# A change to a kernel

A Trainium2 kernel in raw Bass. Each change is traced through the code before it is run; then its result is given, and at the end why.

## The kernel

This version passes the check below. Parts that the changes do not touch are left out, as marked.

~~~python
from contextlib import ExitStack
import concourse.bass as bass
from concourse import mybir
F32 = mybir.dt.float32
ALU = mybir.AluOpType
ACT = mybir.ActivationFunctionType
AX = mybir.AxisListType
P = 128
STRIDE = 4
HEADS = 8
EPS = 1e-5
EXPERTS = 6
# ... lines 13 to 15 left out
def build(nc, x, wq_t, wkv, proj_t, wqkv_t, wgate_t, wfinal_t, vecs, ident_in, masks_in,
          rw1, rb1, rw2, rb2, ew1, eb1, ew2, eb2, ew3, eb3, out):
    NB, C, LOC, N2 = x.shape
    CH = C // P
    PIX = LOC * N2
# ... lines 21 to 28 left out
    GPH = GROUPS // 2
# ... lines 30 to 33 left out
    def at(index, per, n):
        return index * per + n
    def wait(eng, sem, value):
        if not (isinstance(value, int) and value <= 0):
            eng.wait_ge(sem, value)
    class Steps:
        def __init__(self, eng, signal, per):
            self.eng, self.counted, self.per = eng, signal, per
        def start(self, index):
            self.index, self.n = index, 0
        def __call__(self, ins):
            self.n += 1
            ins.then_inc(self.counted, 1)
            self.eng.wait_ge(self.counted, at(self.index, self.per, self.n))
        def finish(self):
            assert self.n == self.per, self.n
    def layer_stats(dve, src, n, tmp, mean_var, step, signal):
        for l in range(n):
            last = dve.bn_stats(tmp[:, l, 0:6], src[:, l, :])
        step(last)
        diff, squares = tmp[:, 0:n, 6], tmp[:, 0:n, 7]
        dve.tensor_tensor(squares, tmp[:, 0:n, 2], tmp[:, 0:n, 5], ALU.add)
        step(dve.tensor_tensor(diff, tmp[:, 0:n, 1], tmp[:, 0:n, 4], ALU.subtract))
        dve.scalar_tensor_tensor(mean_var[:, :, 0], diff, 0.5, tmp[:, 0:n, 4], ALU.mult, ALU.add)
        step(dve.scalar_tensor_tensor(mean_var[:, :, 1], diff, C / 4.0, diff, ALU.mult, ALU.mult))
        step(dve.tensor_tensor(squares, squares, mean_var[:, :, 1], ALU.add))
        dve.tensor_scalar(mean_var[:, :, 1], squares, 1.0 / C, EPS, ALU.mult, ALU.add).then_inc(signal, 1)
    with ExitStack() as whole:
        def sem(name):
            return whole.enter_context(nc.semaphore(name))
# ... lines 64 to 96 left out
        banks = [whole.enter_context(nc.psum_tensor(f"bank{i}", [P, 512], F32)) for i in range(8)]
        def sb(stack, name, *shape):
            return stack.enter_context(nc.sbuf_tensor(name, [P, *shape], F32))
        ident = sb(whole, "ident", P)
        halves = sb(whole, "minus_half", 8)
        def halved(bank):
            return banks[bank][:, :].rearrange("p (a b) -> p a b", a=2)
        with ExitStack() as one:
            X = sb(one, "x_image", CH, PIX)
# ... lines 106 to 123 left out
            SM, E = sb(one, "scores_masked", GPQ, SH), sb(one, "scores", GROUPS, HEADS)
# ... lines 125 to 160 left out
            def _(sp):
                def load_quarter(t, q):
                    wait(sp, s_made, at(t, QUARTERS, q + 1 - QUARTERS))
                    wait(sp, feats_summed, at(t, QUARTERS, q + 1 - QUARTERS))
                    sp.dma_start(X[:, :, q * QP:(q + 1) * QP],
                                 x_img[t, :, :, q * QP:(q + 1) * QP]).then_inc(x_loaded[q], 16)
                def store_h1(a):
                    wait(sp, h1_ready, at(a, 1, 1))
                    sp.dma_start(h1_img[a], H1[:, :, :]).then_inc(h1_stored, 16)
# ... lines 170 to 177 left out
                for dst, src in setup:
                    sp.dma_start(dst, src).then_inc(setup_loads, 16)
# ... lines 180 to 196 left out
                sp.wait_ge(h1_stored, 16 * NB)
            SETUP_LOADS = 16 * (14 + len(VECS))
            @block.tensor
            def _(pe):
                mm = pe.matmul
# ... lines 202 to 218 left out
                for c in range(CH):
                    for m in range(CH):
                        pe.transpose(halved(4)[:, c, m * P:(m + 1) * P], wtmp[:, m, c * P:(c + 1) * P],
                                     ident[:, :]).then_inc(su_p, 1)
# ... lines 223 to 283 left out
                def turn_scores(t, u):
                    wait(pe, e_ready, at(t, 2, u + 1))
                    wait(pe, p_taken, at(t, 2, u))
                    pe.transpose(banks[4][:, 0:P], E[:, u * GPH:(u + 1) * GPH, :].rearrange("p g h -> p (g h)"),
                                 ident[:, :]).then_inc(e_turned, 1)
                def turn_probs(t, u):
                    wait(pe, p_ready, at(t, 2, u + 1))
                    pe.transpose(banks[4][:, 0:P], PE_[:, u, :, :].rearrange("p l n -> p (l n)"),
                                 ident[:, :]).then_inc(p_turned, 1)
# ... lines 293 to 320 left out
                def turn_tokens(a, src, ready, turned):
                    for c in range(CH):
                        for l in range(LH):
                            last = pe.transpose(halved(5)[:, c, l * P:(l + 1) * P], src[:, l, c * P:(c + 1) * P], ident[:, :])
                    last.then_inc(turned, 1)
                def turn_h0(a):
                    wait(pe, h0_ready, at(a, 1, 1))
                    wait(pe, u_var, at(a, 1, 0))
                    turn_tokens(a, H0, h0_ready, h_turned)
                def turn_n(a):
                    wait(pe, n_ready, at(a, 1, 1))
                    wait(pe, h_taken, at(a, 1, 1))
                    turn_tokens(a, NH, n_ready, n_turned)
                def rows_of(bank, w, first, src, made):
                    for m in range(CH):
                        for c in range(CH):
                            last = mm(halved(bank)[:, m, :], w[:, c, first + m * P:first + (m + 1) * P], src[:, c, :],
                                      start=(c == 0), stop=(c == CH - 1))
                    last.then_inc(made, 1)
                def tokens_of(bank, w, first, src, made):
                    for l in range(LH):
                        for c in range(CH):
                            last = mm(halved(bank)[:, l, :], src[:, c, l * P:(l + 1) * P], w[:, c, first:first + C],
                                      start=(c == 0), stop=(c == CH - 1))
                    last.then_inc(made, 1)
# ... lines 346 to 356 left out
                def attn_scores(a, h):
                    if h == 0:
                        wait(pe, ak_taken, at(a, CH, CH))
                    elif h == 1:
# ... lines 361 to 364 left out
                    for i in range(LH):
                        last = mm(halved(6 + h % 2)[:, i, :], QM[:, h, i * P:(i + 1) * P], K[:, h // HPC, :],
                                  start=True, stop=True)
                    last.then_inc(as_made, 1)
                def attn_out(a, m):
# ... lines 370 to 374 left out
                    for j in range(HPC):
                        for i in range(LH):
                            last = mm(banks[6 + m][:, 0:LOC], VS[:, i, m * HPC + j, :], EX[:, m * HPC + j, i, :],
# ... lines 378 to 426 left out
                with pe.Fori(2, NB - 1) as t:
# ... lines 428 to 431 left out
            def _(act):
                def copy(out, in_):
                    return act.activation(out, in_, ACT.Copy)
                act.wait_ge(setup_done, 1)
                def take_r(t):
                    wait(act, r_turned, at(t, 1, 1))
                    wait(act, rb_ready, at(t, 1, 0))
                    act.activation(RT[:, :, :], halved(2), ACT.Copy, scale=1.0 / N2).then_inc(r_taken, 1)
                def take_qn(t):
                    wait(act, qn_turned, at(t, 1, 1))
                    wait(act, q_made, at(t, 1, 0))
                    copy(QN[:, :, :], halved(3)).then_inc(qn_taken, 1)
                def take_q(t):
                    wait(act, q_made, at(t, 1, 1))
                    wait(act, g_made, at(t, HEADS, 0))
                    for m in range(CH):
                        act.activation(Q[:, m, :], halved(2)[:, m, :], ACT.Identity, bias=bq_col[:, m:m + 1],
                                       scale=1.0).then_inc(q_taken, 1)
                def take_g(t, i):
# ... lines 451 to 453 left out
                    copy(G[:, c, :, 2 * pair:2 * pair + 2].rearrange("p l h -> p h l"),
                         halved(i % 2)).then_inc(g_taken, 1)
                def take_xt(t, p):
# ... lines 457 to 460 left out
                    copy(XT[:, 2 * p:2 * p + 2, :], halved(p % 2)).then_inc(xt_taken, 1)
                def exp_scores(t, u):
                    wait(act, e_shifted, at(t, 2, u + 1))
                    act.activation(PE_[:, u, :, :], PE_[:, u, :, :], ACT.Exp).then_inc(e_exped, 1)
                def take_z(t, i):
# ... lines 466 to 468 left out
                    copy(Z[:, c, :, q * GPQ * LPG:(q + 1) * GPQ * LPG],
                         banks[i % 2][:, :].rearrange("p (l h) -> p h l", h=HEADS)).then_inc(z_taken, 1)
                def take_agg(t):
                    wait(act, agg_made, at(t, 1, 1))
                    wait(act, proj_made, at(t, 1, 0))
                    copy(AG[:, :, :], halved(4)).then_inc(agg_taken, 1)
                def take_h(a):
                    wait(act, h_turned, at(a, 1, 1))
                    wait(act, gate_made, at(a, 1, 0))
                    copy(HT[:, :, :], halved(5)).then_inc(h_taken, 1)
                def take_n(a):
                    wait(act, n_turned, at(a, 1, 1))
                    wait(act, av_made, at(a, 1, 0))
                    copy(NT[:, :, :], halved(5)).then_inc(n_taken, 1)
                def take_attn_q(a):
                    wait(act, aq_made, at(a, 1, 1))
                    for m in range(CH):
                        act.activation(AQ[:, m, :], halved(5)[:, m, :], ACT.Identity, bias=aq_bias[:, m:m + 1],
                                       scale=float(D) ** -0.5).then_inc(aq_taken, 1)
                def take_attn_k(a):
                    wait(act, ak_made, at(a, 1, 1))
                    for m in range(CH):
                        act.activation(K[:, m, :], halved(6)[:, m, :], ACT.Identity,
                                       bias=bk_col[:, m:m + 1]).then_inc(ak_taken, 1)
                def take_gate(a):
                    wait(act, gate_made, at(a, 1, 1))
                    wait(act, fin_made, at(a, 1, 0))
                    for m in range(CH):
                        act.activation(GT[:, m, :], halved(5)[:, m, :], ACT.Tanh, bias=gb_half[:, m:m + 1],
                                       scale=0.5).then_inc(gate_taken, 1)
                def exp_attn(a, h):
# ... lines 500 to 503 left out
                    for i in range(LH):
                        act.activation(EX[:, h, i, :], halved(6 + h % 2)[:, i, :], ACT.Exp, bias=nmax[:, h, i:i + 1],
# ... lines 506 to 540 left out
                with act.Fori(2, NB - 1) as t:
# ... lines 542 to 546 left out
            def _(dve):
# ... lines 548 to 555 left out
                dve.tensor_tensor(wtmp, raw_wv, row_b.unsqueeze(1).to_broadcast([P, CH, C]), ALU.mult).then_inc(su_v, 1)
                dve.wait_ge(su_v, 7)
                dve.tensor_reduce(bv_col[:, :, 0], wtmp, AX.X, ALU.add).then_inc(su_v, 1)
                dve.wait_ge(su_v, 8)
                for c in range(CH):
                    dve.tensor_scalar(bv_wide[:, c, :], ones, bv_col[:, c, :], None, ALU.mult).then_inc(su_v, 1)
                dve.tensor_tensor(beta_wide, vcol[:, BETA, :].unsqueeze(2).to_broadcast([P, CH, P]),
                                  ones.unsqueeze(1).to_broadcast([P, CH, P]), ALU.mult).then_inc(su_v, 1)
                n = 11
                for raw in (raw_wk, raw_wv):
                    if raw is raw_wv:
                        dve.wait_ge(su_v, n)
                    dve.tensor_tensor(wtmp if raw is raw_wv else raw_wk, raw,
                                      row_w.unsqueeze(1).to_broadcast([P, CH, C]), ALU.mult).then_inc(su_v, 1)
# ... lines 570 to 572 left out
                    dve.tensor_reduce(wmean[:, :, 0], dst, AX.X, ALU.add).then_inc(su_v, 1)
                    n += 1
                    dve.wait_ge(su_v, n)
                    dve.scalar_tensor_tensor(dst, wmean.to_broadcast([P, CH, C]), -1.0 / C, dst,
                                             ALU.mult, ALU.add).then_inc(su_v, 1)
                    n += 1
                assert n == 17
                dve.wait_ge(su_v, n)
                for h in range(HEADS):
                    dve.tensor_scalar(WKm[:, h, :], raw_wk[:, h // HPC, :], headmask[:, h % HPC:h % HPC + 1], None,
                                      ALU.mult).then_inc(su_v, 1)
                dve.tensor_scalar(gb_half[:, :], vcol[:, BGATE, :], 0.5, None, ALU.mult).then_inc(su_v, 1)
                dve.tensor_scalar(WF[:, :, :], WF[:, :, :], 0.5, None, ALU.mult).then_inc(su_v, 1)
                for c in range(CH):
                    dve.tensor_scalar(WQ[:, c, :], raw_wq[:, c, :], vcol[:, QW, c:c + 1], None, ALU.mult).then_inc(su_v, 1)
                    dve.tensor_scalar(WA[:, c, :], raw_wqkv[:, c, :], vcol[:, GAMMA, c:c + 1], None, ALU.mult).then_inc(su_v, 1)
                SU_P = 2 * CH + 4 * CH + 2 * CH + CH * CH
                dve.wait_ge(su_p, SU_P)
                dve.tensor_copy(bq_col[:, :], banks[0][:, 0:CH]).then_inc(su_v, 1)
                dve.tensor_scalar(aq_bias[:, :], banks[1][:, 0:CH], float(D) ** -0.5, None, ALU.mult).then_inc(su_v, 1)
                dve.tensor_copy(bk_col[:, :], banks[1][:, CH:2 * CH]).then_inc(su_v, 1)
                dve.tensor_copy(vb_row[:, :], banks[2][:, 0:C]).then_inc(su_v, 1)
                dve.tensor_tensor(pb_row[:, :], banks[3][:, 0:C], pb_raw, ALU.add).then_inc(su_v, 1)
                n += HEADS + 2 + 2 * CH + 5
                dve.wait_ge(su_v, n)
                for m in range(CH):
                    for j in range(HPC):
                        h = m * HPC + j
                        dve.tensor_copy(WVm[:, :, h, j * D:(j + 1) * D], halved(4)[:, :, h * D:(h + 1) * D]).then_inc(su_v, 1)
# ... lines 602 to 604 left out
                tstep, astep = Steps(dve, t_chain, T_LINKS), Steps(dve, a_chain, A_LINKS)
                rstep = Steps(dve, r_chain, 4)
                def sum_feats(t, q, c):
                    wait(dve, x_loaded[q], at(t, 16, 16))
                    wait(dve, r_turned, at(t, 1, 0))
                    ins = dve.tensor_reduce(R[:, c, q * LPQ:(q + 1) * LPQ], X[:, c, q * QP:(q + 1) * QP].rearrange(
                        "p (l n) -> p l n", n=N2), AX.X, ALU.add)
                    if c == CH - 1:
                        ins.then_inc(feats_summed, 1)
                def stats(src, n, mean_var, step, signal):
                    layer_stats(dve, src, n, bnt, mean_var, step, signal)
                def stats_r(t):
                    wait(dve, r_taken, at(t, 1, 1))
                    rstep.start(t)
                    stats(RT, LH, mv, rstep, r_var)
                    rstep.finish()
                def norm_q(t):
                    wait(dve, r_rstd, at(t, 1, 1))
                    for l in range(LH):
                        ins = dve.tensor_scalar(QNT[:, l, :], RT[:, l, :], mv[:, l, 0:1], rstd2[:, l:l + 1],
                                                ALU.subtract, ALU.mult)
# ... lines 626 to 630 left out
                def take_scores(t, q):
                    wait(dve, s_made, at(t, QUARTERS, q + 1))
                    dve.tensor_tensor(SM[:, :, :], banks[2 + q % 2][:, :].rearrange("p (g s) -> p g s", g=GPQ),
                                      pixmask[:, :].unsqueeze(1).to_broadcast([P, GPQ, SH]), ALU.mult).then_inc(s_taken, 1)
                    dve.wait_ge(s_taken, at(t, QUARTERS, q + 1))
                    tstep(dve.tensor_reduce(E[:, q * GPQ:(q + 1) * GPQ, :],
                                            SM[:, :, :].rearrange("p g (l h) -> p g h l", h=HEADS), AX.X, ALU.add))
                def by_head(u):
                    return RS[:, u * GPH:(u + 1) * GPH].unsqueeze(2).to_broadcast([P, GPH, HEADS])
                def scale_scores(t, u):
                    wait(dve, pix_rstd, at(t, QUARTERS, 2 * u + 2))
                    half = E[:, u * GPH:(u + 1) * GPH, :]
                    dve.tensor_tensor(half, half, by_head(u), ALU.mult).then_inc(e_ready, 1)
                def over_pixels(ap):
                    return ap.unsqueeze(2).to_broadcast([P, LPG, N2])
                def softmax_shift(t, u):
                    wait(dve, e_turned, at(t, 2, u + 1))
                    src = banks[4][:, 0:P].rearrange("p (l n) -> p l n", n=N2)
                    tstep(dve.tensor_reduce(mx[:, u, :], src, AX.X, ALU.max))
                    dve.tensor_tensor(PE_[:, u, :, :], src, over_pixels(mx[:, u, :]), ALU.subtract).then_inc(e_shifted, 1)
                def softmax_divide(t, u):
                    wait(dve, e_exped, at(t, 2, u + 1))
                    tstep(dve.tensor_reduce(den[:, u, :], PE_[:, u, :, :], AX.X, ALU.add))
                    tstep(dve.reciprocal(den[:, u, :], den[:, u, :]))
                    dve.tensor_tensor(PE_[:, u, :, :], PE_[:, u, :, :], over_pixels(den[:, u, :]), ALU.mult).then_inc(p_ready, 1)
                def take_probs(t, u):
                    wait(dve, p_turned, at(t, 2, u + 1))
                    wait(dve, p_spread, at(t, QUARTERS, 2 * u + 2 - QUARTERS))
                    dve.scalar_tensor_tensor(PR[:, u * GPH:(u + 1) * GPH, :], banks[4][:, 0:P].rearrange("p (g h) -> p g h", h=HEADS),
                                             float(C) ** 0.5, by_head(u), ALU.mult, ALU.mult).then_inc(p_taken, 1)
                def take_h0(t):
# ... lines 662 to 664 left out
                    dve.tensor_tensor(H0[:, :, :], halved(3), RTB[:, :, :], ALU.add).then_inc(h0_ready, 1)
                    dve.wait_ge(h0_ready, at(t, 1, 1))
                def norm_h0(a, t):
# ... lines 668 to 670 left out
                    for l in range(LH):
                        ins = dve.tensor_scalar(NH[:, l, :], H0[:, l, :], amv[:, l, 0:1], arstd[:, l:l + 1],
                                                ALU.subtract, ALU.mult)
                    ins.then_inc(n_ready, 1)
                def take_v(a):
                    wait(dve, av_made, at(a, 1, 1))
                    dve.tensor_tensor(V[:, :, :, :].rearrange("p l h d -> p l (h d)"), halved(7),
                                      vb_row[:, :].unsqueeze(1).to_broadcast([P, LH, C]), ALU.add).then_inc(av_taken, 1)
                def max_attn(a, h):
                    wait(dve, as_made, at(a, HEADS, h + 1))
                    dve.tensor_reduce(nmax[:, h, :], halved(6 + h % 2), AX.X, ALU.max, negate=True).then_inc(as_max, 1)
                def scale_v(a, m):
                    heads = slice(m * HPC, (m + 1) * HPC)
                    wait(dve, as_exped, at(a, HEADS * LH, (m + 1) * HPC * LH))
                    astep(dve.reciprocal(esum[:, heads, :], esum[:, heads, :]))
                    for j in range(HPC):
                        h = m * HPC + j
                        ins = dve.tensor_tensor(VS[:, :, h, j * D:(j + 1) * D], V[:, :, h, :],
                                                esum[:, h, :].unsqueeze(2).to_broadcast([P, LH, D]), ALU.mult)
                    ins.then_inc(vs_ready, 1)
                def gate_out(a, m):
# ... lines 692 to 694 left out
                    dve.scalar_tensor_tensor(O[:, m, :], GT[:, m, :], 1.0, banks[6 + m][:, 0:LOC],
                                             ALU.add, ALU.mult).then_inc(ao_taken, 1)
                def add_attn(a):
                    wait(dve, fin_made, at(a, 1, 1))
                    wait(dve, h0_twice, at(a, 1, 1))
                    astep(dve.tensor_tensor(U[:, :, :], halved(5), H2[:, :, :], ALU.add))
                    stats(U, LH, bmv, astep, u_var)
                def norm_u(a):
                    wait(dve, u_rstd, at(a, 1, 1))
                    wait(dve, h1_stored, at(a, 16, 0))
                    for l in range(LH):
                        ins = dve.tensor_scalar(H1[:, l, :], U[:, l, :], bmv[:, l, 0:1], brstd[:, l:l + 1],
                                                ALU.subtract, ALU.mult)
                    ins.then_inc(h1_ready, 1)
                def image(t, a, more=True):
# ... lines 710 to 750 left out
                    if T:
                        take_h0(t)
                        stats(H0, LH, amv, tstep, h0_var)
                        tstep.finish()
                    if B: astep.finish()
# ... lines 756 to 762 left out
                with dve.Fori(2, NB - 1) as t:
# ... lines 764 to 767 left out
            def _(pool):
                tstep = Steps(pool, pool_t_chain, 3 + 4 * QUARTERS)
# ... lines 770 to 775 left out
                def feats_bias(t):
                    wait(pool, h0_ready, at(t, 1, 0))
                    pool.tensor_tensor(RTB[:, :, :], RT[:, :, :], pb_row[:, :].unsqueeze(1).to_broadcast([P, LH, C]),
                                       ALU.add).then_inc(rb_ready, 1)
                def pixel_rstd(t, q):
# ... lines 781 to 785 left out
                    pool.tensor_tensor(diff, st[:, groups, 1], st[:, groups, 4], ALU.subtract)
                    tstep(pool.tensor_tensor(sq, st[:, groups, 2], st[:, groups, 5], ALU.add))
                    pool.tensor_tensor(sq, sq, c_eps[:, :], ALU.add)
                    tstep(pool.tensor_tensor(diff, diff, diff, ALU.mult))
                    tstep(pool.tensor_tensor(diff, diff, quarter_c[:, :], ALU.mult))
                    tstep(pool.tensor_tensor(sq, sq, diff, ALU.add))
                    root(RS[:, groups], sq, pix_rstd)
                def spread(t, q):
# ... lines 794 to 797 left out
                    pool.tensor_tensor(A[:, g, :, :], PR[:, g, :].unsqueeze(2).to_broadcast([P, GPQ, LPG, HEADS]),
                                       pixmask[:, :].rearrange("p (l h) -> p l h", h=HEADS).unsqueeze(1).to_broadcast(
                                           [P, GPQ, LPG, HEADS]), ALU.mult).then_inc(p_spread, 1)
                def mask_q(a):
                    wait(pool, aq_taken, at(a, CH, CH))
                    wait(pool, as_made, at(a, HEADS, 0))
                    for h in range(HEADS):
                        pool.tensor_tensor(QM[:, h, :], AQ[:, h // HPC, :], headmask[:, h % HPC:h % HPC + 1].to_broadcast([P, LOC]),
                                           ALU.mult).then_inc(qm_ready, 1)
                def h0_parts(t):
# ... lines 808 to 811 left out
                    for l in range(LH):
                        tstep(pool.tensor_tensor(H2[:, l, :], H0[:, l, :], H0[:, l, :], ALU.add))
                    for l in range(LH):
                        ins = pool.tensor_tensor(H2[:, l, :], H2[:, l, :], bf_row[:, :], ALU.add)
                        if l < LH - 1:
                            tstep(ins)
                    ins.then_inc(h0_twice, 1)
                def u_root(a):
                    wait(pool, u_var, at(a, 1, 1))
                    wait(pool, h1_ready, at(a, 1, 0))
                    root(brstd[:, :], bmv[:, :, 1], u_rstd)
                def image(t, a, more=True):
                    T, B = t is not None, a is not None
                    if B: mask_q(a)
                    if T:
                        tstep.start(t)
                        feats_bias(t)
                        for q in range(QUARTERS):
                            pixel_rstd(t, q)
                        spread(t, 0)
                        spread(t, 1)
                        spread(t, 2)
                        spread(t, 3)
                        if more: feats_rstd(t + 1)
                    if B: u_root(a)
                    if T:
                        h0_parts(t)
                        tstep.finish()
                feats_rstd(0)
                image(0, None)
                image(1, 0)
                with pool.Fori(2, NB - 1) as t:
                    image(t, t - 1)
                image(NB - 1, NB - 2, more=False)
                image(None, NB - 1)
        TOK = 512
# ... lines 848 to 863 stand in the diff
            B3 = two.enter_context(nc.sbuf_tensor("expert_b3", [E6, C], F32))
            RW1, RW2 = sb(two, "router_w1", CH, P), sb(two, "router_w2", E6)
# ... lines 866 to 874 stand in the diff
            A1, A2 = sb(two, "hidden1", CH, TOK), sb(two, "hidden2", CH, TOK)
            ACC = sb(two, "combined", TT, C)
            fst, fmv, frstd = sb(two, "bn_ffn", TT, 8), sb(two, "mean_var_ffn", TT, 2), sb(two, "rstd_ffn", TT)
# ... lines 878 to 884 stand in the diff
                def load_tokens(i, slot):
                    wait(sp, f_var, at(i, 1, -1))
# ... lines 887 to 896 stand in the diff
                                     (RB1[:, :], rb1.rearrange("(p o) -> p o", o=1))):
# ... lines 898 to 907 stand in the diff
                with sp.Fori(1, CHUNKS // 2) as j:
                    for k in range(2):
                        load_tokens(2 * j + k, k)
                        store(2 * j + k - 2)
                store(CHUNKS - 2)
                store(CHUNKS - 1)
                sp.wait_ge(out_stored, 16 * CHUNKS)
            @block.tensor
# ... lines 916 to 1043 stand in the diff
                        if m == 0:
# ... lines 1045 to 1093 stand in the diff
                    pool.wait_ge(f_var, at(i, 1, 1))
                    wait(pool, f_ready, at(i, 1, 0))
                    pool.tensor_tensor(frstd[:, :], fmv[:, :, 1], halves[:, 0:TT], ALU.pow).then_inc(f_rstd, 1)
                chunk(0)
                with pool.Fori(1, CHUNKS) as i:
                    chunk(i)
def kernel(**inputs):
    import numpy as np
    import concourse.bacc as bacc
    from concourse.bass_utils import run_bass_kernel_spmd
    arrays, aps = prepare(inputs, np, bacc)
    nc = aps.pop("nc")
    build(nc, **aps)
    r = run_bass_kernel_spmd(nc, [arrays], core_ids=[0])
    return r.results[0]["out_dram"]
def prepare(inputs, np, bacc):
    def t(name):
        return np.ascontiguousarray(np.asarray(inputs[name]).T)
    def a(name):
        return np.ascontiguousarray(inputs[name])
    x = a("x")
    n, c, h, w = x.shape
    x = np.ascontiguousarray(x.reshape(n, c, h // STRIDE, STRIDE, w // STRIDE, STRIDE).transpose(0, 1, 2, 4, 3, 5)).reshape(
        n, c, -1, STRIDE ** 2)
    p = np.arange(P)
    sh = (np.arange(64) // HEADS)[None, :] == (p // STRIDE ** 2)[:, None]
    hm = np.arange(4)[None, :] == (p // 32)[:, None]
    before = np.broadcast_to((np.arange(EXPERTS)[None, :] < np.arange(EXPERTS)[:, None]).ravel(), (P, EXPERTS ** 2))
    data = {
        "x": x, "wq_t": t("L0_tok_Wq"), "wkv": a("L0_tok_Wkv"), "proj_t": t("L0_tok_proj_w"),
# ... lines 1124 to 1126 left out
        "rw1": a("L0_ffn_router_w1"), "rb1": a("L0_ffn_router_b1"), "rw2": a("L0_ffn_router_w2"), "rb2": a("L0_ffn_router_b2"),
        "ew1": a("L0_ffn_expert_w1"), "eb1": a("L0_ffn_expert_b1"), "ew2": a("L0_ffn_expert_w2"), "eb2": a("L0_ffn_expert_b2"),
        "ew3": a("L0_ffn_expert_w3"), "eb3": a("L0_ffn_expert_b3"),
# ... lines 1130 to 1137 left out
~~~

## The check

Each version is built for the chip and then run in the instruction-level simulator with its race detector on. The run must end, and the outputs must be finite and agree with the reference within bounds. A version can fail by a data race, a semaphore race, a deadlock, NaN or inf, wrong values, a read of memory that it has not written, or a refusal by the build. The simulator fills memory that was never written with NaN and refuses most reads of bytes that still belong to an earlier tile.

## Change 1, to the kernel above

~~~diff
--- before.py
+++ after.py
@@ -848,16 +848,17 @@
         TT = TOK // P
         CHUNKS = NB * LOC // TOK
         E6 = EXPERTS
-        STAGES = E6 + 2
-        w_loads, tok_loaded, out_stored = sem("expert_weights_loaded"), [sem(f"tok_loaded{i}") for i in range(2)], sem("out_stored")
+        E_L = E6 * CH
+        w_loads, expert_loaded = sem("ffn_biases_loaded"), [sem(f"expert{e}_loaded") for e in range(E6)]
+        tok_loaded, out_stored = [sem(f"tok_loaded{i}") for i in range(2)], sem("out_stored")
         m_turned, m_taken = sem("m_turned"), sem("m_taken")
-        rh_made, rh_taken, logits_made, logits_taken = sem("rh_made"), sem("rh_taken"), sem("logits_made"), sem("logits_taken")
+        rh_made, rh_taken, logits_made = sem("rh_made"), sem("rh_taken"), sem("logits_made")
         rt_shifted, rt_exped = sem("router_shifted"), sem("router_exped")
         wt_ready, wt_turned, wt_taken, b3_made = sem("route_ready"), sem("route_turned"), sem("route_taken"), sem("b3_made")
         l1_made, l1_taken, l2_made, l2_taken = sem("l1_made"), sem("l1_taken"), sem("l2_made"), sem("l2_taken")
         l3_made, l3_taken = sem("l3_made"), sem("l3_taken")
         f_var, f_rstd, f_ready = sem("f_var"), sem("f_rstd"), sem("f_ready")
-        f_chain = sem("ffn_vector_steps")
+        route_chain, weigh_chain, norm_chain = sem("route_steps"), sem("weigh_steps"), sem("norm_steps")
         with ExitStack() as two:
             W1, W2, W3 = (sb(two, f"expert_w{n}", E6, CH, C) for n in (1, 2, 3))
             B1, B2 = sb(two, "expert_b1", E6, CH), sb(two, "expert_b2", E6, CH)
@@ -866,9 +867,10 @@
             RB1, RB2 = sb(two, "router_b1", 1), sb(two, "router_b2", E6)
             before = sb(two, "expert_before", E6, E6)
             HTOK = sb(two, "tokens", 2, TT, C)
-            HC = sb(two, "tokens_turned", CH, TOK)
+            HC = sb(two, "tokens_turned", 2, CH, TOK)
             RH = sb(two, "router_hidden", TOK)
-            LG, PB_, PX = sb(two, "logits", TT, E6), sb(two, "probs", TT, E6), sb(two, "weights_top2", TT, E6)
+            LG, PB_, EL = sb(two, "logits", TT, E6), sb(two, "probs", TT, E6), sb(two, "router_exp", TT, E6)
+            PX = sb(two, "weights_top2", 2, TT, E6)
             l_mx, l_den = sb(two, "logit_max", TT), sb(two, "weight_sum", TT)
             gt, eq, rank = sb(two, "larger", TT, E6, E6), sb(two, "equal_before", TT, E6, E6), sb(two, "rank", TT, E6)
             WTT = two.enter_context(nc.sbuf_tensor("weights_turned", [E6, TT, P], F32))
@@ -878,7 +880,9 @@
             OUT = sb(two, "out_tokens", TT, C)
             tok_view = h1_dram.rearrange("(i k p) c -> i p k c", k=TT, p=P)
             out_view = out.rearrange("b l c -> (b l) c").rearrange("(i k p) c -> i p k c", k=TT, p=P)
-            WLOADS = 3 * E6 + 10
+            WLOADS = 10
+            PAIRS2 = CHUNKS // 2
+            assert PAIRS2 >= 2
             block = two.enter_context(nc.Block())
             @block.sync
             def _(sp):
@@ -887,10 +891,8 @@
                     sp.dma_start(HTOK[:, slot, :, :], tok_view[i]).then_inc(tok_loaded[slot], 16)
                 sp.wait_ge(h1_stored, 16 * NB)
                 load_tokens(0, 0)
-                for e in range(E6):
-                    for W, w in ((W1, ew1), (W2, ew2), (W3, ew3)):
-                        sp.dma_start(W[:, e, :, :], w[e].rearrange("(c p) n -> p c n", p=P)).then_inc(w_loads, 16)
-                load_tokens(1, 1)
+                sp.dma_start(RW1[:, :, :], rw1.rearrange("(c p) n -> p c n", p=P)).then_inc(w_loads, 16)
+                sp.dma_start(RW2[:, :], rw2).then_inc(w_loads, 16)
                 with nc.allow_non_contiguous_dma(reason="biases, once"):
                     for dst, src in ((B1[:, :, 0], eb1[:, 0:P].rearrange("e p -> p e")), (B1[:, :, 1], eb1[:, P:C].rearrange("e p -> p e")),
                                      (B2[:, :, 0], eb2[:, 0:P].rearrange("e p -> p e")), (B2[:, :, 1], eb2[:, P:C].rearrange("e p -> p e")),
@@ -898,10 +900,12 @@
                         sp.dma_start(dst, src, allow_slow_non_contiguous=True).then_inc(w_loads, 16)
                 sp.dma_start(RB2[:, :], rb2.partition_broadcast(P)).then_inc(w_loads, 16)
                 sp.dma_start(B3[:, :], eb3).then_inc(w_loads, 16)
-                sp.dma_start(RW1[:, :, :], rw1.rearrange("(c p) n -> p c n", p=P)).then_inc(w_loads, 16)
-                sp.dma_start(RW2[:, :], rw2).then_inc(w_loads, 16)
                 sp.dma_start(before[:, :, :], masks_in[:, SH + HPC:SH + HPC + E6 * E6].rearrange(
                     "p (a b) -> p a b", a=E6)).then_inc(w_loads, 16)
+                for e in range(E6):
+                    for W, w in ((W1, ew1), (W2, ew2), (W3, ew3)):
+                        sp.dma_start(W[:, e, :, :], w[e].rearrange("(c p) n -> p c n", p=P)).then_inc(expert_loaded[e], 16)
+                load_tokens(1, 1)
                 def store(i):
                     wait(sp, f_ready, at(i, 1, 1))
                     sp.dma_start(out_view[i], OUT[:, :, :]).then_inc(out_stored, 16)
@@ -916,128 +920,163 @@
             def _(pe):
                 mm = pe.matmul
                 pe.wait_ge(w_loads, 16 * WLOADS)
-                def router(i, half, slot):
-                    pe.wait_ge(tok_loaded[slot], at(half, 16, 16))
-                    for c in range(CH):
-                        wait(pe, m_taken, at(i, CH, c))
-                        for k in range(TT):
-                            last = pe.transpose(banks[6][:, k * P:(k + 1) * P], HTOK[:, slot, k, c * P:(c + 1) * P], ident[:, :])
-                        last.then_inc(m_turned, 1)
+                def turn_tokens(i, half, slot, c):
+                    if c == 0:
+                        pe.wait_ge(tok_loaded[slot], at(half, 16, 16))
+                    wait(pe, m_taken, at(i, CH, c))
+                    for k in range(TT):
+                        last = pe.transpose(banks[6][:, k * P:(k + 1) * P], HTOK[:, slot, k, c * P:(c + 1) * P], ident[:, :])
+                    last.then_inc(m_turned, 1)
+                def router(i, slot):
                     pe.wait_ge(m_taken, at(i, CH, CH))
                     wait(pe, wt_taken, at(i, 1, 0))
                     for c in range(CH):
-                        last = mm(banks[7][:, :], RW1[:, c, :], HC[:, c, :], start=(c == 0), stop=(c == CH - 1))
+                        last = mm(banks[7][:, :], RW1[:, c, :], HC[:, slot, c, :], start=(c == 0), stop=(c == CH - 1))
                     last.then_inc(rh_made, 1)
                 def logits(i):
                     pe.wait_ge(rh_taken, at(i, 1, 1))
                     for k in range(TT):
                         last = mm(banks[7][:, k * E6:(k + 1) * E6], RH[:, k * P:(k + 1) * P], RW2[:, :], start=True, stop=True)
                     last.then_inc(logits_made, 1)
-                def turn_route(i):
+                def turn_route(i, slot):
                     pe.wait_ge(wt_ready, at(i, 1, 1))
                     for k in range(TT):
-                        last = pe.transpose(banks[7][0:E6, k * P:(k + 1) * P], PX[:, k, :], ident[:, :])
+                        last = pe.transpose(banks[7][0:E6, k * P:(k + 1) * P], PX[:, slot, k, :], ident[:, :])
                     last.then_inc(wt_turned, 1)
-                def layer(i, e, W, src, first_bank, made):
+                def open_sum(i):
+                    pe.wait_ge(wt_taken, at(i, 1, 1))
+                    wait(pe, l3_taken, at(i, E6 + 1, 0))
+                    for k in range(TT):
+                        last = mm(halved(4 + k // 2)[:, k % 2, :], WTT[:, k, :], B3[:, :], start=True, stop=True)
+                    last.then_inc(b3_made, 1)
+                def hidden(W, e, src, first_bank, made):
                     for m in range(CH):
                         for c in range(CH):
                             last = mm(banks[first_bank + m][:, :], W[:, e, c, m * P:(m + 1) * P], src[:, c, :],
                                       start=(c == 0), stop=(c == CH - 1))
                         last.then_inc(made, 1)
-                def chunk(i, half, slot):
-                    router(i, half, slot)
-                    for s in range(STAGES):
-                        if s < E6:
-                            wait(pe, l1_taken, at(i, E6 * CH, s * CH))
-                            layer(i, s, W1, HC, 0, l1_made)
-                        if s == 0:
-                            logits(i)
-                        if 1 <= s <= E6:
-                            pe.wait_ge(l1_taken, at(i, E6 * CH, s * CH))
-                            wait(pe, l2_taken, at(i, E6 * CH, (s - 1) * CH))
-                            layer(i, s - 1, W2, A1, 2, l2_made)
-                        if s == 2:
-                            turn_route(i)
-                            pe.wait_ge(wt_taken, at(i, 1, 1))
-                            wait(pe, l3_taken, at(i, E6 + 1, 0))
-                            for k in range(TT):
-                                last = mm(halved(4 + k // 2)[:, k % 2, :], WTT[:, k, :], B3[:, :], start=True, stop=True)
-                            last.then_inc(b3_made, 1)
-                        if s >= 2:
-                            e = s - 2
-                            pe.wait_ge(l2_taken, at(i, E6 * CH, (e + 1) * CH))
-                            pe.wait_ge(l3_taken, at(i, E6 + 1, e + 1))
-                            for k in range(TT):
-                                for c in range(CH):
-                                    last = mm(halved(4 + k // 2)[:, k % 2, :], A2[:, c, k * P:(k + 1) * P], W3[:, e, c, :],
-                                              start=(c == 0), stop=(c == CH - 1))
-                            last.then_inc(l3_made, 1)
-                for k in range(2):
-                    chunk(k, 0, k)
-                with pe.Fori(1, CHUNKS // 2) as j:
-                    for k in range(2):
-                        chunk(2 * j + k, j, k)
+                def layer1(i, e, slot):
+                    wait(pe, l1_taken, at(i, E_L, e * CH))
+                    hidden(W1, e, HC[:, slot, :, :], 0, l1_made)
+                def layer2(i, e):
+                    pe.wait_ge(l1_taken, at(i, E_L, (e + 1) * CH))
+                    wait(pe, l2_taken, at(i, E_L, e * CH))
+                    hidden(W2, e, A1, 2, l2_made)
+                def layer3(i, e):
+                    pe.wait_ge(l2_taken, at(i, E_L, (e + 1) * CH))
+                    pe.wait_ge(l3_taken, at(i, E6 + 1, e + 1))
+                    for k in range(TT):
+                        for c in range(CH):
+                            last = mm(halved(4 + k // 2)[:, k % 2, :], A2[:, c, k * P:(k + 1) * P], W3[:, e, c, :],
+                                      start=(c == 0), stop=(c == CH - 1))
+                    last.then_inc(l3_made, 1)
+                def chunk(i, half, slot, first=False, final=False):
+                    for e in range(E6):
+                        if first:
+                            pe.wait_ge(expert_loaded[e], 16 * 3)
+                        layer1(i, e, slot)
+                        if not final:
+                            if e == 4: turn_tokens(i + 1, half + slot, 1 - slot, 0)
+                            if e == 5: logits(i + 1)
+                        if e == 2: open_sum(i)
+                        if e >= 1:
+                            layer2(i, e - 1)
+                        elif not first:
+                            layer2(i - 1, E6 - 1)
+                        if e == 1: turn_route(i, slot)
+                        if e == 4 and not final: turn_tokens(i + 1, half + slot, 1 - slot, 1)
+                        if e >= 2:
+                            layer3(i, e - 2)
+                        elif not first:
+                            layer3(i - 1, e + E6 - 2)
+                        if e == 4 and not final: router(i + 1, 1 - slot)
+                    if final:
+                        layer3(i, E6 - 2)
+                        layer2(i, E6 - 1)
+                        layer3(i, E6 - 1)
+                for c in range(CH):
+                    turn_tokens(0, 0, 0, c)
+                router(0, 0)
+                logits(0)
+                chunk(0, 0, 0, first=True)
+                chunk(1, 0, 1)
+                if PAIRS2 > 2:
+                    with pe.Fori(1, PAIRS2 - 1) as j:
+                        for k in range(2):
+                            chunk(2 * j + k, j, k)
+                chunk(CHUNKS - 2, PAIRS2 - 1, 0)
+                chunk(CHUNKS - 1, PAIRS2 - 1, 1, final=True)
             @block.scalar
             def _(act):
                 act.wait_ge(w_loads, 16 * WLOADS)
                 def exp(i, n):
                     act.wait_ge(rt_shifted, at(i, 2, n))
-                    act.activation(PX[:, :, :], PX[:, :, :], ACT.Exp).then_inc(rt_exped, 1)
-                def chunk(i):
+                    act.activation(EL[:, :, :], EL[:, :, :], ACT.Exp).then_inc(rt_exped, 1)
+                def route(i, slot):
                     for c in range(CH):
                         act.wait_ge(m_turned, at(i, CH, c + 1))
-                        if c == 0:
-                            wait(act, l1_made, at(i, E6 * CH, 0))
-                        act.activation(HC[:, c, :], banks[6][:, :], ACT.Copy).then_inc(m_taken, 1)
+                        act.activation(HC[:, slot, c, :], banks[6][:, :], ACT.Copy).then_inc(m_taken, 1)
                     act.wait_ge(rh_made, at(i, 1, 1))
                     wait(act, logits_made, at(i, 1, 0))
                     act.activation(RH[:, :], banks[7][:, :], ACT.Relu, bias=RB1[:, 0:1]).then_inc(rh_taken, 1)
+                def chunk(i, slot, final=False):
                     for e in range(E6):
                         for m in range(CH):
-                            act.wait_ge(l1_made, at(i, E6 * CH, e * CH + m + 1))
+                            act.wait_ge(l1_made, at(i, E_L, e * CH + m + 1))
                             if m == 0:
-                                wait(act, l2_made, at(i, E6 * CH, e * CH))
+                                wait(act, l2_made, at(i, E_L, e * CH))
                             act.activation(A1[:, m, :], banks[m][:, :], ACT.Relu, bias=B1[:, e, m:m + 1]).then_inc(l1_taken, 1)
-                        if e < 2:
-                            exp(i, e + 1)
-                chunk(0)
-                with act.Fori(1, CHUNKS) as i:
-                    chunk(i)
+                        if e == 0: exp(i, 2)
+                        if e == 4 and not final: route(i + 1, 1 - slot)
+                        if e == 5 and not final: exp(i + 1, 1)
+                route(0, 0)
+                exp(0, 1)
+                chunk(0, 0)
+                chunk(1, 1)
+                if PAIRS2 > 2:
+                    with act.Fori(1, PAIRS2 - 1) as j:
+                        for k in range(2):
+                            chunk(2 * j + k, k)
+                chunk(CHUNKS - 2, 0)
+                chunk(CHUNKS - 1, 1, final=True)
             @block.vector
             def _(dve):
-                step = Steps(dve, f_chain, 19)
+                rstep, wstep, nstep = Steps(dve, route_chain, 11), Steps(dve, weigh_chain, 4), Steps(dve, norm_chain, 4)
                 dve.wait_ge(w_loads, 16 * WLOADS)
                 def six(ap):
                     return ap.unsqueeze(2).to_broadcast([P, TT, E6])
                 def softmax_logits(i):
+                    rstep.start(i)
                     dve.wait_ge(logits_made, at(i, 1, 1))
-                    step(dve.tensor_tensor(LG[:, :, :], banks[7][:, 0:TT * E6].rearrange("p (k e) -> p k e", e=E6),
+                    rstep(dve.tensor_tensor(LG[:, :, :], banks[7][:, 0:TT * E6].rearrange("p (k e) -> p k e", e=E6),
                                            RB2[:, :].unsqueeze(1).to_broadcast([P, TT, E6]), ALU.add))
-                    step(dve.tensor_reduce(l_mx[:, :], LG[:, :, :], AX.X, ALU.max))
-                    wait(dve, wt_turned, at(i, 1, 0))
-                    dve.tensor_tensor(PX[:, :, :], LG[:, :, :], six(l_mx[:, :]), ALU.subtract).then_inc(rt_shifted, 1)
+                    rstep(dve.tensor_reduce(l_mx[:, :], LG[:, :, :], AX.X, ALU.max))
+                    dve.tensor_tensor(EL[:, :, :], LG[:, :, :], six(l_mx[:, :]), ALU.subtract).then_inc(rt_shifted, 1)
                     dve.wait_ge(rt_exped, at(i, 2, 1))
-                    step(dve.tensor_reduce(l_den[:, :], PX[:, :, :], AX.X, ALU.add))
-                    step(dve.reciprocal(l_den[:, :], l_den[:, :]))
-                    step(dve.tensor_tensor(PB_[:, :, :], PX[:, :, :], six(l_den[:, :]), ALU.mult))
+                    rstep(dve.tensor_reduce(l_den[:, :], EL[:, :, :], AX.X, ALU.add))
+                    rstep(dve.reciprocal(l_den[:, :], l_den[:, :]))
+                    rstep(dve.tensor_tensor(PB_[:, :, :], EL[:, :, :], six(l_den[:, :]), ALU.mult))
                 def choose(i):
                     mine = PB_[:, :, :].unsqueeze(3).to_broadcast([P, TT, E6, E6])
                     other = PB_[:, :, :].unsqueeze(2).to_broadcast([P, TT, E6, E6])
                     first = before[:, :, :].unsqueeze(1).to_broadcast([P, TT, E6, E6])
-                    step(dve.tensor_tensor(gt[:, :, :, :], other, mine, ALU.is_gt))
-                    step(dve.tensor_tensor(eq[:, :, :, :], other, mine, ALU.is_equal))
-                    step(dve.tensor_tensor(eq[:, :, :, :], eq[:, :, :, :], first, ALU.mult))
-                    step(dve.tensor_tensor(gt[:, :, :, :], gt[:, :, :, :], eq[:, :, :, :], ALU.add))
-                    step(dve.tensor_reduce(rank[:, :, :], gt[:, :, :, :], AX.X, ALU.add))
-                    step(dve.tensor_reduce(l_mx[:, :], PB_[:, :, :], AX.X, ALU.max))
-                    dve.tensor_tensor(PX[:, :, :], PB_[:, :, :], six(l_mx[:, :]), ALU.subtract).then_inc(rt_shifted, 1)
-                def weigh(i):
+                    rstep(dve.tensor_tensor(gt[:, :, :, :], other, mine, ALU.is_gt))
+                    rstep(dve.tensor_tensor(eq[:, :, :, :], other, mine, ALU.is_equal))
+                    rstep(dve.tensor_tensor(eq[:, :, :, :], eq[:, :, :, :], first, ALU.mult))
+                    rstep(dve.tensor_tensor(gt[:, :, :, :], gt[:, :, :, :], eq[:, :, :, :], ALU.add))
+                    rstep(dve.tensor_reduce(rank[:, :, :], gt[:, :, :, :], AX.X, ALU.add))
+                    rstep(dve.tensor_reduce(l_mx[:, :], PB_[:, :, :], AX.X, ALU.max))
+                    dve.tensor_tensor(EL[:, :, :], PB_[:, :, :], six(l_mx[:, :]), ALU.subtract).then_inc(rt_shifted, 1)
+                    rstep.finish()
+                def weigh(i, slot):
+                    wstep.start(i)
                     dve.wait_ge(rt_exped, at(i, 2, 2))
-                    step(dve.tensor_scalar(rank[:, :, :], rank[:, :, :], 1.5, None, ALU.is_lt))
-                    step(dve.tensor_tensor(PX[:, :, :], PX[:, :, :], rank[:, :, :], ALU.mult))
-                    step(dve.tensor_reduce(l_den[:, :], PX[:, :, :], AX.X, ALU.add))
-                    step(dve.reciprocal(l_den[:, :], l_den[:, :]))
-                    dve.tensor_tensor(PX[:, :, :], PX[:, :, :], six(l_den[:, :]), ALU.mult).then_inc(wt_ready, 1)
+                    wstep(dve.tensor_scalar(rank[:, :, :], rank[:, :, :], 1.5, None, ALU.is_lt))
+                    wstep(dve.tensor_tensor(EL[:, :, :], EL[:, :, :], rank[:, :, :], ALU.mult))
+                    wstep(dve.tensor_reduce(l_den[:, :], EL[:, :, :], AX.X, ALU.add))
+                    wstep(dve.reciprocal(l_den[:, :], l_den[:, :]))
+                    dve.tensor_tensor(PX[:, slot, :, :], EL[:, :, :], six(l_den[:, :]), ALU.mult).then_inc(wt_ready, 1)
+                    wstep.finish()
                 def take_l2(i, e):
                     for m in range(CH):
                         dve.wait_ge(l2_made, at(i, E6 * CH, e * CH + m + 1))
@@ -1045,49 +1084,65 @@
                             wait(dve, l3_made, at(i, E6, e))
                         dve.tensor_scalar(A2[:, m, :], banks[2 + m][:, :], B2[:, e, m:m + 1], 0.0,
                                           ALU.add, ALU.max).then_inc(l2_taken, 1)
-                def take_b3(i, slot):
+                def take_route(i):
                     dve.wait_ge(wt_turned, at(i, 1, 1))
                     dve.tensor_copy(WTT[:, :, :], banks[7][0:E6, :].rearrange("e (k p) -> e k p", p=P)).then_inc(wt_taken, 1)
+                def take_b3(i, slot):
                     dve.wait_ge(b3_made, at(i, 1, 1))
+                    wait(dve, f_ready, at(i, 1, 0))
                     for b in range(TT // 2):
                         last = dve.tensor_tensor(ACC[:, 2 * b:2 * b + 2, :], halved(4 + b), HTOK[:, slot, 2 * b:2 * b + 2, :], ALU.add)
                     last.then_inc(l3_taken, 1)
-                def take_l3(i, e):
+                def take_l3(i, e, slot):
                     dve.wait_ge(l3_made, at(i, E6, e + 1))
                     dve.wait_ge(l3_taken, at(i, E6 + 1, e + 1))
                     for k in range(TT):
-                        last = dve.scalar_tensor_tensor(ACC[:, k, :], halved(4 + k // 2)[:, k % 2, :], PX[:, k, e:e + 1],
+                        last = dve.scalar_tensor_tensor(ACC[:, k, :], halved(4 + k // 2)[:, k % 2, :], PX[:, slot, k, e:e + 1],
                                                         ACC[:, k, :], ALU.mult, ALU.add)
                     last.then_inc(l3_taken, 1)
                 def norm(i):
+                    nstep.start(i)
                     dve.wait_ge(l3_taken, at(i, E6 + 1, E6 + 1))
-                    layer_stats(dve, ACC, TT, fst, fmv, step, f_var)
+                    layer_stats(dve, ACC, TT, fst, fmv, nstep, f_var)
+                    nstep.finish()
                     dve.wait_ge(f_rstd, at(i, 1, 1))
                     wait(dve, out_stored, at(i, 16, 0))
                     for k in range(TT):
                         last = dve.tensor_scalar(OUT[:, k, :], ACC[:, k, :], fmv[:, k, 0:1], frstd[:, k:k + 1],
                                                  ALU.subtract, ALU.mult)
                     last.then_inc(f_ready, 1)
-                def chunk(i, slot):
-                    step.start(i)
-                    softmax_logits(i)
-                    choose(i)
-                    take_l2(i, 0)
-                    weigh(i)
-                    take_b3(i, slot)
-                    take_l2(i, 1)
-                    take_l3(i, 0)
-                    for e in range(2, E6):
-                        take_l2(i, e)
-                        take_l3(i, e - 1)
-                    take_l3(i, E6 - 1)
-                    norm(i)
-                    step.finish()
-                for k in range(2):
-                    chunk(k, k)
-                with dve.Fori(1, CHUNKS // 2) as j:
-                    for k in range(2):
-                        chunk(2 * j + k, k)
+                def chunk(i, slot, first=False, final=False):
+                    for e in range(E6):
+                        if e == 1: take_route(i)
+                        if e == 2: take_b3(i, slot)
+                        if e >= 1:
+                            take_l2(i, e - 1)
+                        elif not first:
+                            take_l2(i - 1, E6 - 1)
+                        if e >= 2:
+                            take_l3(i, e - 2, slot)
+                        elif not first:
+                            take_l3(i - 1, e + E6 - 2, 1 - slot)
+                        if e == 0: weigh(i, slot)
+                        if e == 1 and not first: norm(i - 1)
+                    if not final:
+                        softmax_logits(i + 1)
+                        choose(i + 1)
+                    else:
+                        take_l3(i, E6 - 2, slot)
+                        take_l2(i, E6 - 1)
+                        take_l3(i, E6 - 1, slot)
+                        norm(i)
+                softmax_logits(0)
+                choose(0)
+                chunk(0, 0, first=True)
+                chunk(1, 1)
+                if PAIRS2 > 2:
+                    with dve.Fori(1, PAIRS2 - 1) as j:
+                        for k in range(2):
+                            chunk(2 * j + k, k)
+                chunk(CHUNKS - 2, 0)
+                chunk(CHUNKS - 1, 1, final=True)
             @block.gpsimd
             def _(pool):
                 def chunk(i):
~~~

### Trace

1. The diff, hunk by hunk.
 - Semaphores: `logits_taken` goes, and so does the constant `STAGES`. `expert_loaded[0..5]` arrive, and `f_chain` splits into three chains.
 - Buffers: `HC` gets two slots, `EL` is new [P, TT, E6], and `PX` gets two slots.
 - `WLOADS = 10`, `PAIRS2`, and an assert.
 - SP: RW1 and RW2 load early. Expert weights count on `expert_loaded[e]`, and `load_tokens(1, 1)` follows them.
 - PE: expert layers become a pipeline across chunks. Banks are 0/1 layer1, 2/3 layer2, 4/5 layer3, 6 tokens, 7 router.
 - ACT: `route` and the first `exp` of chunk i+1 run inside chunk i.
 - DVE: `norm(i-1)` moves into chunk i, and the route of i+1 to the end of chunk i.

2. Do the load counts match the waits? `w_loads` now counts RW1, RW2, four B1/B2 halves, RB1, RB2, B3 and `before`: 10, as in `WLOADS`. Each `expert_loaded[e]` gets three DMAs of 16, and PE waits `16 * 3`, the full total, so no partial count can meet it. `layer1(0, e)`, `layer2(0, e-1)` and `layer3(0, e-2)` all come after that wait for their expert. Chunk 1 onward uses weights already waited for.

3. Do the `Steps` counts hold? The route has LG, l_mx, l_den, reciprocal and PB_ (5), then six in `choose`: 11. `weigh` has 4, and `layer_stats` has 4. Each chain starts once per chunk, with indices 0, 1, 2 in order.

4. Can the prologue run? PE turns c=0 of chunk 0 into bank 6. ACT copies it, `m_taken`=1, and PE turns c=1. `router(0,0)` waits `m_taken`>=2. ACT makes RH, `logits(0)` waits `rh_taken`>=1, and DVE writes EL with `rt_shifted`=1. ACT `exp(0,1)` is next in its program, and `choose(0)` raises `rt_shifted` to 2. Nothing waits in a circle.

5. Chunk 0, e=0 to 3.
 - PE layer1(0,0) gives `l1_made`=2. ACT fills A1, then `exp(0,2)` with `rt_shifted`>=2. DVE `weigh(0,0)` has `rt_exped`>=2, and `wt_ready`=1.
 - PE e=1: layer1(0,1) on `l1_taken`>=2, layer2(0,0), `turn_route` on `wt_ready`>=1. DVE takes the route, then l2.
 - PE e=2: layer1(0,2) needs `l1_taken`>=4, and ACT needs `l2_made`>=2, already made. `open_sum` needs `wt_taken`>=1. layer2(0,1) needs `l2_taken`>=2, and layer3(0,0) `l3_taken`>=1 from `take_b3`.
 - DVE `take_l2(0,1)` waits `l3_made`>=1. Could that be circular? layer3(0,0) asks only `l2_taken`>=2, from DVE e=1, so it is free. e=3 repeats this with each value one expert on.

6. Chunk 0, e=4, where turning and routing interleave. PE issues layer1(0,4), turn c=0 on `tok_loaded[1]`>=16, layer2(0,3), then turn c=1 on `m_taken`>=3. ACT must first finish A1 for e=4, which needs `l2_made`>=8. layer2(0,3) stands before the second turn, so that is met. After layer3(0,2), whose `l3_taken`>=3 comes from DVE e=3, `router(1,1)` waits `m_taken`>=4 and `wt_taken`>=1. ACT then sees `rh_made`>=2 and `logits_made`>=1. At e=5 `logits(1)` has `rh_taken`>=2. ACT's e=5 needs `l2_made`>=10 from layer2(0,4), which follows the logits and needs `l1_taken`>=10, already there.

7. The chunk boundary. DVE `softmax_logits(1)` waits `logits_made`>=2 and then `rt_exped`>=3. ACT `exp(1,1)` follows its e=5 work, which depends on nothing later in DVE. PE chunk 1 e=0: layer1(1,0) on `l1_taken`>=12, layer2(0,5) on `l2_taken`>=10, layer3(0,4) on `l3_taken`>=5; all are made by DVE e=5. ACT's A1 for (1,0) waits `l2_made`>=12, made by layer2(0,5). DVE then does `take_l2(0,5)`, `take_l3(0,4)` and `weigh(1,1)` on `rt_exped`>=4. At e=1 `turn_route(1)` sees `wt_ready`>=2, and layer3(0,5) sees `l3_taken`>=6. `take_l2(1,0)` waits `l3_made`>=6, which is that layer3, and PE asks for nothing of DVE e=1 before it. `norm(0)` sees `l3_taken`>=7, and so does `open_sum(1)`. The boundary does not lock.

8. Middle and end. In the loop, i=2j+k takes tokens of i+1 with `half + slot`. For i=3 (j=1, slot 1) that is half 2, slot 0, value 48, and load(4) is slot 0's third. SP's load(2) needs `f_var`>=1, made by `norm(0)` in chunk 1 e=1, before PE's e=4 needs it. load(3) needs `f_var`>=2 from chunk 2 e=1. `norm(1)` wants `out_stored`>=16, and store(0) sits after load(2) only. The last chunk: layer3(i,4), layer2(i,5), layer3(i,5) against DVE l3(4), l2(5), l3(5). The l2 wait is `l3_made` of 5 in the chunk, already issued. With `PAIRS2`=2 the loop is skipped and chunks 0 to 3 are all printed. The value of NB is left out, so the assert cannot be evaluated.

9. Is any slot overwritten while read?
 - `HC[1-slot]` is written at ACT e=4 of chunk i. Its last readers, `layer1(i-1, 5)`, completed before ACT's `l1_made` wait for that expert.
 - `PX[:, slot]` is written by `weigh(i+2)`. Its last readers are `turn_route(i)`, closed by `wt_turned`, and `take_l3(i,5)`, closed by `norm(i)`'s wait on `l3_taken`.
 - PX is read as a pointer scalar on the engine that wrote it, which the Trainium skill's VectorE page measured as stale for two consecutive ops with no semaphore between them. `take_route` waits `wt_turned`, which PE raises after `wt_ready`.
 - EL and l_den are rewritten by the next softmax after `weigh`'s unstepped last read. The same `wt_turned` wait covers it.
 - l_mx, last read by `choose`'s final subtract, is covered by `rt_exped`.
 - ACC: `take_b3(i)` overwrites what `norm(i-1)` reads, and the added `wait(dve, f_ready, at(i, 1, 0))` closes it. The same wait covers fmv before the next norm.
 - WTT: rewritten by `take_route(i)`, after `take_b3(i-1)` waited `b3_made`.
 - HTOK: load(i) waits `f_var`>=i-1, after `take_b3(i-2)` and the turns of i-2. For its read of HTOK, `take_b3(i)` relies on `b3_made`, downstream of PE's `tok_loaded` wait.

10. PSUM banks. The Trainium skill's PSUM page makes two engines in one bank and quadrant an error. Bank 7 goes RH (PE), read by ACT until `rh_taken`; logits, read by DVE, with PE's next write behind `wt_ready`; the turned route, read until `wt_taken`, with `router(i+1)` waiting `at(i+1, 1, 0)`. Banks 0/1 wait all of `l1_taken`, 2/3 all of `l2_taken`, 4/5 `l3_taken` up to the previous expert, and 6 `m_taken`. No pair overlaps.

11. Could two sources satisfy one wait? Each compute semaphore has one incrementing engine. `tok_loaded[s]` gets its next 16 only after an `f_var` that lies downstream of PE's earlier wait. That closes too.

12. Legality and space. `HC[:, slot, :, :]` passed as `src` is indexed as three dims, matching `A1[:, c, :]`. Operands start at partition 0, and GpSimd gains none. Growth is about 4 KiB for HC plus under 1 KiB, and seven more semaphores. The rest of those totals is left out, and the growth is small.

13. No fault was found. The riskiest new access is `take_b3(i)` writing ACC near the delayed `norm(i-1)`; `wait(dve, f_ready, at(i, 1, 0))` closes it. What remains is unseen lines and the value of NB. The forecast is a pass.

Verdict before the run: it passes the check (chance of passing: 90 in 100).

### Result

The version passed the check.

## Why change 1 passed

A near version failed with a data race:

~~~text
RaceCondition: Single-core race (core 0)
WRITE(combined) without proper synchronization with prior op READ(combined) which is DVE instruction #3813, but this WRITE is only synchronized with DVE instructions through #3812.
Prior Instruction I-5613 : DVE TensorScalarPtr wait:S[f_rstd]>=1 out=[dt.float32@out_tokens_set:[[1024, 128], [1, 256]]] in=[dt.float32@combined_set:[[1024, 128], [1, 256]], dt.float32@mean_var_ffn_set:[[8, 128], [1, 1]], dt.float32@rstd_ffn_set:[[4, 128], [1, 1]]] op0=AluOpType.subtract reverse0=False op1=AluOpType.mult reverse1=False apply_transpose=False is_tensor_scalar_addr=False is_scalar_tensor_tensor=False is_tensor_tensor_scan=False negate_second_output=False 
[cut]
~~~

From that version to this one:

~~~diff
--- before.py
+++ after.py
@@ -1090,4 +1090,5 @@
                 def take_b3(i, slot):
                     dve.wait_ge(b3_made, at(i, 1, 1))
+                    wait(dve, f_ready, at(i, 1, 0))
                     for b in range(TT // 2):
                         last = dve.tensor_tensor(ACC[:, 2 * b:2 * b + 2, :], halved(4 + b), HTOK[:, slot, 2 * b:2 * b + 2, :], ALU.add)
~~~

The easiest place to break was ACC between chunks. `norm(i - 1)` now runs at `e == 1` of chunk i, and `take_b3(i, slot)` overwrites ACC at `e == 2`. The normalising reads of ACC raise only `f_ready`, on the last of them. Neither of `take_b3`'s other ordering sources covers them: `b3_made` comes from `open_sum(i)`, which waits `l3_taken` for the previous chunk's sums, not for the norm, and the reads come after `f_rstd`.

The added `wait(dve, f_ready, at(i, 1, 0))` closes this: chunk 1 waits for 1, the mark of `norm(0)`.

The near version lacks only that line. Its message names a WRITE of `combined` not synchronized with DVE read #3813, only through #3812. The read is a `TensorScalarPtr` with `wait:S[f_rstd]>=1`, writing `out_tokens` from `combined`: the first scalar of `norm(0)`. The writer is not named; it is likely `take_b3(1)`'s `tensor_tensor`.

The deciding rule comes from the message, that program order on the Vector engine does not order a write after a read. The code shows which semaphore marks that read. The Trainium skill's VectorE page measures only a read after a write, so what the chip would do here is not run.

The trace in hindsight. The forecast was right. Steps 9 and 13 decided it: they name `take_b3(i)` writing ACC near the delayed `norm(i-1)`, and the `f_ready` wait that closes it.

Step 5 is false in "asks only `l2_taken`>=2": `layer3(0, 0)` also waits `l3_taken`>=1, which `take_b3(0)` raises before `take_l2(0, 1)`, so no lock follows. Step 7 is false in "all are made by DVE e=5": `l1_taken`>=12 is raised by ACT's activations into A1; only the other two come from DVE.

Step 8 left the assert open because NB is not printed, and step 12 left the full totals of space and semaphores unformed; the pass settles both for the tested build.

To carry over. When a software pipeline moves a chunk's last reads of a single buffer into the next chunk, check that a wait or an explicit drain orders the next first write after them, even when both sit on one Vector queue.
